# A change to a kernel

A Trainium2 kernel in raw Bass. Each change is traced through the code before it is run; then its result is given, and at the end why.

## The inputs

The reference program's inputs, by name, type and shape:

~~~text
x: float32 [4, 512, 512]
ctx_2048: float32 [4, 1024, 512]
mask_BxS2_bf1: bool [4, 1024]
L0_attn_wq_comp: float32 [512, 128]
L0_attn_wq_up: float32 [128, 2048]
L0_attn_wk: float32 [512, 128]
L0_attn_wv: float32 [512, 128]
L0_attn_q_norm_w: float32 [128]
L0_attn_k_norm_w: float32 [128]
L0_attn_sink_logit: float32 [16]
L0_attn_out_w1: float32 [4, 512, 512]
L0_attn_out_w2: float32 [2048, 512]
L0_xattn_Wq: float32 [512, 512]
L0_xattn_Wk: float32 [512, 128]
L0_xattn_Wv: float32 [512, 128]
L0_xattn_Wo: float32 [512, 512]
L0_ffn_w_gate: float32 [2048, 512]
L0_ffn_w_up: float32 [2048, 512]
L0_ffn_w_down: float32 [512, 2048]
~~~

## The kernel

This version passes the check below. Parts that the changes do not touch are left out, as marked.

~~~python
import concourse.bass as bass
from concourse import mybir
from contextlib import ExitStack
F32 = mybir.dt.float32
F32R = mybir.dt.float32r
BF16 = mybir.dt.bfloat16
U8 = mybir.dt.uint8
U32 = mybir.dt.uint32
ALU = mybir.AluOpType
ACT = mybir.ActivationFunctionType
AXX = mybir.AxisListType.X
P = 128
B, T, D = 4, 512, 512
DC = D // P
TILES = B * T // P
# ... lines 16 to 19 left out
STEPS = TILES * GROUPS
# ... lines 21 to 25 left out
F = 2048
FFN_CHUNKS = 24
MAGIC = 1.5 * 2.0 ** 23
# ... lines 29 to 37 left out
class CrossFetch:
    def __init__(self, nc, stack, shared, ctx_t, wq, wk, wv):
        def sem(name):
            return stack.enter_context(nc.semaphore("x_" + name))
# ... lines 42 to 61 left out
def decoder_layer(nc, ins, out):
# ... lines 63 to 66 left out
    with ExitStack() as stack:
        shared = stack.enter_context(nc.sbuf_tensor("shared", [P, 9216], F32))
        ident = stack.enter_context(nc.sbuf_tensor("ident", [P, P], F32))
        ident_bf = stack.enter_context(nc.sbuf_tensor("ident_bf", [P, P], BF16))
# ... lines 71 to 80 left out
        phase_self_attention(nc, ins["x"].rearrange("b t d -> (b t) d"), x1, ins["L0_attn_wq_comp"], ins["L0_attn_wq_up"],
                             ins["L0_attn_wk"], ins["L0_attn_wv"], ins["L0_attn_q_norm_w"], ins["L0_attn_k_norm_w"],
                             ins["L0_attn_sink_logit"], ins["L0_attn_out_w1"], ins["L0_attn_out_w2"],
                             ins["c_rope"], ins["c_window"], ins["c_ident"], shared, w_mean, ident, ident_bf, rows, x1_stored,
# ... lines 85 to 88 left out
        phase_feed_forward(nc, x2, out.rearrange("b t d -> (b t) d"), ins["c_had"], shared, ident, ident_bf, x2_stored, w_mean,
                           ffn_quant, ffn_in, ffn_x, ffn_x_in, hq_first, first_max)
def phase_self_attention(nc, x_rows, x1_rows, wq_comp, wq_up, wk, wv, q_norm_w, k_norm_w, sink,
                         w1t, w2, c_rope, c_window, c_ident, shared, w_mean, ident, ident_bf, rows, x1_stored, ffn_w, ffn_quant, ffn_total, fetch):
    with ExitStack() as stack:
        def sb(name, shape, dt=F32):
            return stack.enter_context(nc.sbuf_tensor("a_" + name, shape, dt))
        def ps(name, shape=(P, 512)):
            return stack.enter_context(nc.psum_tensor("a_" + name, list(shape), F32))
        sems = []
        def sem(name):
            sems.append(stack.enter_context(nc.semaphore("a_" + name)))
            return sems[-1]
# ... lines 102 to 218 left out
        def tile_of(c, ahead):
            return (c + ahead) // 4 if (c + ahead) % 4 == 0 and 0 <= (c + ahead) // 4 < TILES else None
# ... lines 221 to 244 left out
        def _(sp):
# ... lines 246 to 291 left out
            for c in range(STEPS + 4):
# ... lines 293 to 307 left out
                if c == 57:
                    sp.wait_ge(qckT_made, TILES)
                    fetch.late(sp, x1_rows)
                if c % 4 == 3 and 0 <= (c - 7) // 4 < TILES:
# ... lines 312 to 314 left out
                    if t + XR1 < TILES:
                        load_x(t + XR1)
        @block.scalar
        def _(act):
# ... lines 319 to 328 left out
            act.activation(ident_bf[:, :], ident[:, :], ACT.Copy).then_inc(round_ready, 1)
# ... lines 330 to 333 left out
            for c in CS:
# ... lines 335 to 367 left out
                if 0 <= c - 24 < FFN_CHUNKS:
# ... lines 369 to 371 left out
                    act.activation(f_raw[:, k % 2, :], f_raw[:, k % 2, :], ACT.Copy, scale=f_scale[:, k // 8:k // 8 + 1], bias=MAGIC)\
# ... lines 373 to 412 left out
        def _(dve):
            dve.memset(half_neg[:, :], -0.5).then_inc(const_ready, 1)
            dve.memset(f_clip[:, :], MAGIC + 1.0).then_inc(const_ready, 1)
            dve.wait_ge(const_in, 96)
            dve.tensor_tensor(out=qk_w[:, :], in0=norm_w[:, 0, :], in1=norm_w[:, 1, :], op=ALU.mult).then_inc(const_ready, 1)
            dve.tensor_scalar(neg_sinks[:, :], sinks[:, :], -1.0, None, ALU.mult).then_inc(const_ready, 1)
            dve.wait_ge(const_ready, 4)
            def split_part(m):
                dve.wait_ge(part_hi_ready, m + 1)
                dve.tensor_tensor(out=parts[m][2], in0=raw_part(m), in1=parts[m][1].bitcast(F32), op=ALU.subtract)\
                    .then_inc(part_lo_ready, 1)
            for c in CS:
                t = tile_of(c, 9)
                if t is not None:
# ... lines 427 to 431 left out
                    dve.tensor_scalar(ln_var[:, :], mv[:, 1:2], EPS_LN, None, ALU.add).then_inc(var_ready, 1)
                t = tile_of(c, 8)
                if t is not None:
                    dve.wait_ge(rstd_ready, t + 1)
                    dve.tensor_scalar(ln_bias[:, :], mv[:, 0:1], ln_rstd[:, :], -1.0, ALU.mult, ALU.mult).then_inc(bias_ready, 1)
                for m in {-7: (0, 1, 2), -4: (3, 4), -3: (5, 6)}.get(c, ()):
                    split_part(m)
                if 0 <= c - 25 < FFN_CHUNKS:
                    k = c - 25
                    dve.wait_ge(f_clip_ready, k + 1)
                    dve.tensor_scalar(f_quant[:, k % 4, :], f_quant[:, k % 4, :], 2.0, 1.0, ALU.min, ALU.subtract).then_inc(f_quant_ready, 1)
                t = tile_of(c, 6)
                if t is not None:
                    dve.wait_ge(hT_hi_ready, t + 1)
                    dve.tensor_tensor(out=hT_lo[:, :, :], in0=ps_front[:, :].rearrange("p (a b) -> p a b", a=DC),
                                      in1=hT_hi[:, :, :].bitcast(F32), op=ALU.subtract).then_inc(hT_lo_ready, 1)
                t = tile_of(c, 5)
                if t is not None:
                    dve.wait_ge(k_ss_ready, t + 1)
                    dve.tensor_scalar(k_ss[:, 1:2], k_ss[:, 0:1], 1.0 / P, EPS_RMS, ALU.mult, ALU.add).then_inc(k_eps_ready, 1)
                t = tile_of(c, 3)
                if t is not None:
                    dve.wait_ge(qckT_hi_ready, 2 * t + 2)
                    dve.tensor_tensor(out=qcT_lo[:, t % 2, :], in0=ps_front[:, 0:P], in1=qcT_hi[:, t % 2, :].bitcast(F32),
                                      op=ALU.subtract).then_inc(qckT_lo_ready, 1)
                    cols = slice(t % TPB * P, t % TPB * P + P)
                    dve.tensor_tensor(out=kT_lo[:, cols], in0=ps_front[:, P:2 * P], in1=kT_hi[:, cols].bitcast(F32),
                                      op=ALU.subtract).then_inc(qckT_lo_ready, 1)
                if c % 4 == 3 and 0 <= (c - 7) // 4 < TILES:
# ... lines 461 to 464 left out
                    dve.tensor_tensor(out=x1[:, t % 2, :], in0=ps_out[:, :], in1=xt[:, t % XR1, :], op=ALU.add).then_inc(x1_ready, 1)
                for m in merged_heads(c):
                    dve.wait_ge(w12_hi_ready, m + 1)
                    dve.tensor_tensor(out=w12_lo[:, m, :], in0=merge_bank(m), in1=w12_hi[:, m, :].bitcast(F32), op=ALU.subtract)\
                        .then_inc(w12_lo_ready, 1)
                if 0 <= c < STEPS:
# ... lines 471 to 478 left out
                    for j in range(G1):
                        dve.tensor_scalar(neg_max[:, c % 2, j:j + 1], s_max[:, c % 2, j:j + 1], neg_r[:, c % 4, j:j + 1],
                                          neg_sinks[:, G1 * g + j:G1 * g + j + 1], ALU.mult, ALU.min).then_inc(neg_max_ready, 1)
                if 0 <= c - 2 < STEPS:
                    k = c - 2
                    dve.wait_ge(aT_hi_ready, k + 1)
                    dve.tensor_tensor(out=aT_lo[:, k % 2, :], in0=ps_a[:, :], in1=aT_hi[:, k % 2, :].bitcast(F32), op=ALU.subtract)\
                        .then_inc(aT_lo_ready, 1)
                if 0 <= c + 1 < STEPS:
                    k = c + 1
                    dve.wait_ge(q_r_ready, k + 1)
                    dve.tensor_scalar(neg_r[:, k % 4, :], q_r[:, k % 4, :], -1.0, None, ALU.mult).then_inc(neg_r_ready, 1)
                    dve.wait_ge(qT_hi_ready, k + 1)
                    dve.tensor_tensor(out=qT_lo[:, k % 2], in0=ps_qT[:, :].rearrange("p (a b) -> p a b", a=G1),
                                      in1=qT_hi[:, k % 2].bitcast(F32), op=ALU.subtract).then_inc(qT_lo_ready, 1)
                if 0 <= c - 1 < STEPS:
# ... lines 495 to 498 left out
                    dve.tensor_tensor(out=pT_own[:, :].rearrange("p (a b) -> p a b", a=G1), in0=ps_pT[:, :].rearrange("p (a b) -> p a b", a=G1),
                                      in1=own_part, op=ALU.mult).then_inc(pT_own_ready, 1)
                    if len(blocks(k // 4)) == 2:
                        dve.tensor_tensor(out=pT_prev[:, :].rearrange("p (a b) -> p a b", a=G1), in0=ps_pT[:, :].rearrange("p (a b) -> p a b", a=G1),
                                          in1=prev_part, op=ALU.mult).then_inc(pT_prev_ready, 1)
                if 0 <= c + 2 < STEPS:
                    k = c + 2
                    dve.wait_ge(q_sq_ready, k + 1)
                    dve.tensor_reduce(out=q_ss[:, k % 2, :], in_=q_sq[:, :, :], axis=AXX, op=ALU.add).then_inc(q_ss_ready, 1)
                    dve.wait_ge(q_ss_ready, k + 1)
                    dve.tensor_scalar(q_ss[:, k % 2, :], q_ss[:, k % 2, :], P * EPS_RMS, None, ALU.add).then_inc(q_eps_ready, 1)
                    if 0 <= c < FFN_CHUNKS:
                        dve.wait_ge(f_abs_in[c % 4], 16 * (c // 4 + 1))
                        dve.tensor_reduce(out=f_part[:, c:c + 1], in_=f_abs[:, c % 4, :], axis=AXX, op=ALU.add,
                                          apply_absolute_value=True).then_inc(f_part_ready, 1)
                    if c in (8, 16, 24):
                        m = c // 8 - 1
                        dve.wait_ge(f_part_ready, 8 * m + 8)
                        dve.tensor_reduce(out=f_sum[:, m:m + 1], in_=f_part[:, 8 * m:8 * m + 8], axis=AXX, op=ALU.add).then_inc(f_sum_ready, 1)
                    if c in (14, 22, 30):
                        m = c // 8 - 1
                        dve.wait_ge(f_all_in, 16 * (m + 1))
                        dve.tensor_reduce(out=f_total[:, m:m + 1], in_=f_all[:, m, :], axis=AXX, op=ALU.add).then_inc(f_total_ready, 1)
                        dve.wait_ge(f_total_ready, m + 1)
                        dve.tensor_scalar(w_mean[:, m:m + 1], f_total[:, m:m + 1], 1.0 / (D * F), EPS_Q, ALU.mult, ALU.max)\
# ... lines 524 to 530 left out
        def _(pool):
            pool.wait_ge(const_ready, 4)
            pool.wait_ge(const_in, 96)
            def rotate(x, tmp, n4, heads, mul_ready, count, rope_ready):
# ... lines 535 to 537 left out
                pool.tensor_tensor(out=tmp[:, :, 0, :], in0=x[:, :, 0:ROT], in1=cos, op=ALU.mult).then_inc(mul_ready, 1)
                pool.tensor_tensor(out=tmp[:, :, 1, 0:32], in0=x[:, :, 32:64], in1=nsin, op=ALU.mult).then_inc(mul_ready, 1)
                pool.tensor_tensor(out=tmp[:, :, 1, 32:64], in0=x[:, :, 0:32], in1=psin, op=ALU.mult).then_inc(mul_ready, 1)
                pool.wait_ge(mul_ready, count)
                pool.tensor_tensor(out=x[:, :, 0:ROT], in0=tmp[:, :, 0, :], in1=tmp[:, :, 1, :], op=ALU.add).then_inc(rope_ready, 1)
            for c in CS:
# ... lines 544 to 547 left out
                if 0 <= c + 2 < STEPS:
# ... lines 549 to 552 left out
                    pool.tensor_tensor(out=q_sq[:, :, :], in0=q[:, k % 2], in1=q[:, k % 2], op=ALU.mult).then_inc(q_sq_ready, 1)
# ... lines 554 to 556 left out
                if t is not None:
# ... lines 558 to 562 left out
                    pool.tensor_tensor(out=qck[:, P:], in0=qck[:, P:], in1=qk_w[:, :], op=ALU.mult).then_inc(k_w_ready, 1)
                if 0 <= c < STEPS:
                    g = c % 4
                    pool.wait_ge(neg_max_ready, 4 * c + 4)
                    pool.tensor_tensor(out=sink_arg[:, c % 2, :], in0=neg_max[:, c % 2, :], in1=sinks[:, G1 * g:G1 * g + G1],
                                       op=ALU.add).then_inc(sink_arg_ready, 1)
                    pool.wait_ge(sink_exp_ready, c + 1)
                    pool.wait_ge(exp_ready, 4 * c + 4)
                    pool.tensor_tensor(out=den[:, c % 2, :], in0=row_sum[:, c % 2, :], in1=sink_exp[:, c % 2, :], op=ALU.add)\
                        .then_inc(den_ready, 1)
                    pool.wait_ge(inv_ready, c + 1)
                    pool.tensor_tensor(out=p[:, c % 2, :, :], in0=p[:, c % 2, :, :],
                                       in1=inv_den[:, c % 2, :].unsqueeze(2).to_broadcast([P, G1, P]), op=ALU.mult).then_inc(p_ready, 1)
# ... lines 576 to 730 left out
def phase_cross_attention(nc, x1_rows, x2_rows, ctx_t, mask, wo, c_slopes, c_slope_cols, c_key_rows, c_max_rows, shared, ident, rows, x1_stored,
                          x2_stored, fetch, ffn_quant, ffn_in, ffn_x, ffn_x_in, hq_first, first_max):
    with ExitStack() as stack:
        def sb(name, shape, dt=F32):
            return stack.enter_context(nc.sbuf_tensor("x_" + name, shape, dt))
        def ps(name, shape):
            return stack.enter_context(nc.psum_tensor("x_" + name, list(shape), F32))
        sems = []
        def sem(name):
            sems.append(stack.enter_context(nc.semaphore("x_" + name)))
            return sems[-1]
# ... lines 742 to 830 left out
        def jobs_until(name, part, batch):
            return finished.index((name, part, batch)) + 1
# ... lines 833 to 845 left out
        def _(sp):
# ... lines 847 to 895 left out
            for j in range(2):
                sp.wait_ge(x1_stored[j], 16 * (TILES // 2))
# ... lines 898 to 958 left out
        def _(act):
# ... lines 960 to 975 left out
            def evacuate(name, i, b):
# ... lines 977 to 982 left out
                if name == "Q":
                    if b and i == 0:
                        act.wait_ge(q_spread[3], queries_spread(3, b - 1))
                    elif b or i == 3:
# ... lines 987 to 1005 left out
            for i in range(TPB):
                act.wait_ge(first_norm_made, i + 1)
                bank = (ps_a[:, 0, :], ps_a[:, 1, :], ps_o[0][:, :], ps_o[1][:, :])[i]
                act.activation(hT[:, :, i * P:(i + 1) * P], bank.rearrange("p (c n) -> p c n", c=DC), ACT.Copy)\
# ... lines 1010 to 1023 left out
            for c, r in UNITS:
# ... lines 1025 to 1057 left out
                if (c, r) == (HEADS, 0):
                    act.wait_ge(first_max_ready, 3)
                    act.activation(first_row, first_row, ACT.Copy, scale=first_max[:, 2:3], bias=MAGIC).then_inc(first_round_ready, 1)
# ... lines 1061 to 1063 left out
                if work:
# ... lines 1065 to 1067 left out
                    elif r < 2:
# ... lines 1069 to 1071 left out
        def _(dve):
            dve.memset(half_neg[:, :], -0.5).then_inc(half_ready, 1)
            dve.memset(eps[:, :], EPS_LN).then_inc(half_ready, 1)
            dve.memset(clip_bias[:, :], MAGIC + QB - 1.0).then_inc(half_ready, 1)
# ... lines 1076 to 1081 left out
            def biases(b):
                dve.wait_ge(rstd_ready, b + 1)
                for i in range(TPB):
                    dve.tensor_scalar(ln_bias[:, i:i + 1], mv[:, i, 0:1], ln_rstd[:, i:i + 1], -1.0, ALU.mult, ALU.mult)\
                        .then_inc(bias_ready, 1)
            def first_mask_to_row():
                dve.wait_ge(mask_in, 16)
                for j in range(2):
                    dve.tensor_scalar(mask_row[32 * j:32 * j + 1, :], mask_u8[32 * j:32 * j + 1, j * 512:(j + 1) * 512],
                                       MASKED, MASKED, ALU.mult, ALU.subtract).then_inc(mask_ready, 1)
# ... lines 1092 to 1094 left out
            def evacuate(name, i, b):
                done = jobs_until(name, i, b)
                dve.wait_ge(job_made, done)
                if name == "K":
                    dve.wait_ge(job_hi_ready, highs_until[(name, i, b)])
                    cols = slice(i * 512, (i + 1) * 512)
                    dve.tensor_tensor(out=k_lo[:, cols], in0=ps_j[:, :], in1=k_hi[:, cols].bitcast(F32), op=ALU.subtract)\
                        .then_inc(job_read, 1)
                if name == "Q":
                    dve.wait_ge(job_hi_ready, highs_until[(name, i, b)])
                    dve.scalar_tensor_tensor(out=q_lo[:, :], in0=ps_j[:, :], scalar=QSCALE, in1=q_hi[:, :].bitcast(F32),
                                             op0=ALU.mult, op1=ALU.subtract).then_inc(job_read, 1)
                if name == "V":
                    dve.wait_ge(job_hi_ready, highs_until[(name, i, b)])
                    at = V[:, b % 2, 4 * i:4 * i + 4, :, :]
                    dve.tensor_tensor(out=at[:, :, :, DH:2 * DH],
                                      in0=ps_j[:, :].rearrange("p (t g d) -> p t g d", g=GX, d=DH),
                                      in1=at[:, :, :, 0:DH].bitcast(F32), op=ALU.subtract).then_inc(job_read, 1)
                if name == "out":
                    residual(ps_j, TPB * b + i)
            def residual(bank, k):
                dve.wait_ge(res_in[k % 3], 16 * (k // 3 + 1))
                dve.tensor_tensor(out=x1t[:, k % 3, :], in0=bank[:, :], in1=x1t[:, k % 3, :], op=ALU.add).then_inc(job_read, 1)
            def last_residual(bank, i):
# ... lines 1119 to 1123 left out
                dve.tensor_tensor(out=last_rows(i), in0=bank, in1=last_rows(i), op=ALU.add).then_inc(job_read, 1)
# ... lines 1125 to 1135 left out
            def numerator(k):
                j, G = k % HPG, k // HPG
                dve.wait_ge(o_copied, k + 1)
                dve.tensor_tensor(out=num[j * DH:(j + 1) * DH, G % 2, :], in0=ps_o[k % 2][0:DH, :], in1=pv_lo, op=ALU.add)\
                    .then_inc(num_ready, 1)
            def inverse(G, k):
                if k == 0:
                    dve.wait_ge(den_copied, HPG * (G + 1))
                part = den[:, G % 2, k * P:(k + 1) * P]
                dve.reciprocal(part, part).then_inc(inv_ready, 1)
# ... lines 1146 to 1150 left out
            def first_k(i):
# ... lines 1152 to 1154 left out
                dve.tensor_tensor(out=k_lo[:, cols], in0=ps_b[:, i, :], in1=k_hi[:, cols].bitcast(F32), op=ALU.subtract)\
# ... lines 1156 to 1169 left out
            def first_q_lo(i):
                hi, lo = q_stage(i, 0)
                dve.wait_ge(first_q_hi_ready, i + 1)
                dve.scalar_tensor_tensor(out=lo, in0=(ps_j[:, :], ps_x[:, :])[i], scalar=QSCALE, in1=hi.bitcast(F32),
                                         op0=ALU.mult, op1=ALU.subtract).then_inc(first_q_ready, 1)
            dve.wait_ge(first_q_made, 1)
            for j in range(2):
                dve.wait_ge(first_heads_hi_ready, j + 1)
                dve.scalar_tensor_tensor(out=Q[2 * DH:3 * DH, j, :], in0=ps_j[j * DH:(j + 1) * DH, :], scalar=QSCALE,
                                         in1=Q[0:DH, j, :].bitcast(F32), op0=ALU.mult, op1=ALU.subtract).then_inc(first_heads_lo_ready, 1)
            first_q_lo(0)
            for c, r in UNITS:
# ... lines 1182 to 1198 left out
                if r == 2 and 0 <= c + 1 < HEADS:
                    dve.wait_ge(max_made, c + 2)
                    dve.tensor_tensor(out=Q[ROWS:ROWS + 7, (c + 1) % HX, :].rearrange("a (j n) -> a j n", j=TPB),
                                      in0=ps_x[0:7, 0:P].unsqueeze(1).to_broadcast([7, TPB, P]),
                                      in1=max_places.rearrange("a (j n) -> a j n", j=TPB), op=ALU.mult).then_inc(max_row_ready, 1)
# ... lines 1204 to 1209 left out
                if c == HEADS - 1 and r >= 2:
# ... lines 1211 to 1213 left out
                    dve.tensor_tensor(out=p_lo[:, v % 3, blocks], in0=p[:, v % 3, blocks], in1=p_hi[:, r, blocks].bitcast(F32), op=ALU.subtract)\
# ... lines 1215 to 1222 left out
                if (c, r) == (HEADS - 2, 0):
                    dve.wait_ge(first_rstd_ready, 1)
                    dve.tensor_scalar(ln_bias[:, 0:1], mv[:, 0, 0:1], ln_rstd[:, 0:1], -1.0, ALU.mult, ALU.mult).then_inc(first_bias_ready, 1)
                if (c, r) == (HEADS - 1, 2):
# ... lines 1227 to 1230 left out
                    dve.tensor_scalar(first_max[:, 1:2], first_max[:, 0:1], EPS_Q, 1.0 / QB, ALU.max, ALU.mult).then_inc(first_max_ready, 1)
# ... lines 1232 to 1249 left out
        def _(pool):
            def deviations(b):
                pool.wait_ge(mv_ready, TPB * (b + 1))
                pool.tensor_tensor(out=ln_var[:, :], in0=mv[:, :, 1], in1=eps[:, :], op=ALU.add).then_inc(var_ready, 1)
                pool.wait_ge(var_ready, b + 1)
                pool.tensor_tensor(out=ln_rstd[:, :], in0=ln_var[:, :], in1=half_neg[:, :], op=ALU.pow).then_inc(rstd_ready, 1)
            def normalise(G):
# ... lines 1257 to 1260 left out
                pool.tensor_tensor(out=aT[:, G % (GX + 1), :], in0=num[:, G % 2, :], in1=den[:, G % 2, :], op=ALU.mult).then_inc(aT_ready, 1)
# ... lines 1262 to 1271 left out
            for c, r in UNITS:
                v, b, hh = 4 * c + r, c // HX, c % HX
                if 0 <= c < HEADS and v != 4 * HEADS - 2:
# ... lines 1275 to 1280 left out
                    pool.tensor_tensor(out=p_lo[:, v % 3, blocks], in0=p[:, v % 3, blocks], in1=p_hi[:, r, blocks].bitcast(F32), op=ALU.subtract)\
# ... lines 1282 to 1286 left out
                if (c, r) == (HEADS - 3, 1):
                    pool.wait_ge(first_mv_ready, 1)
                    pool.tensor_tensor(out=ln_var[:, 0:1], in0=mv[:, 0, 1:2], in1=eps[:, 0:1], op=ALU.add).then_inc(first_var_ready, 1)
# ... lines 1290 to 1293 left out
            G = HEADS // HPG - 1
            pool.wait_ge(num_ready, HEADS)
            pool.wait_ge(job_made, jobs_until("out", 3, (G - GX - 1) // GX))
            for k in range(TPB):
                cols = slice(k * P, (k + 1) * P)
                pool.wait_ge(inv_ready, 4 * G + k + 1)
                pool.tensor_tensor(out=aT[:, G % (GX + 1), cols], in0=num[:, G % 2, cols], in1=den[:, G % 2, cols], op=ALU.mult).then_inc(aT_ready, 1)
        @block.tensor
        def _(pe):
# ... lines 1303 to 1328 left out
            for i in range(TPB):
                bank = (ps_a[:, 0, :], ps_a[:, 1, :], ps_o[0][:, :], ps_o[1][:, :])[i]
                pe.wait_ge(h_ready, i + 1)
                for a in range(DC):
                    last = pe.transpose(bank[:, a * P:(a + 1) * P], xt[:, i, a * P:(a + 1) * P], ident[:, :])
# ... lines 1334 to 1345 left out
            for c, r in UNITS:
# ... lines 1347 to 1395 left out
                if 0 <= w < 4 * HEADS:
# ... lines 1397 to 1406 left out
                    bank = ps_o[kw % 2]
                    if w < 4 * HEADS - 2:
                        pe.wait_ge(lo_ready, w + 1)
                    elif w == 4 * HEADS - 2:
# ... lines 1411 to 1414 left out
                    for j in range(2):
                        vs = V[:, bw % 2, 2 * rw + j, gw, :]
                        pe.matmul(bank[0:ROWS, :], vs, p_hi[:, rw, j], start=(rw == 0 and j == 0), stop=False)
                        last = pe.matmul(bank[0:ROWS, :], vs, p_lo[:, w % 3, j], start=False, stop=(rw == 3 and j == 1))
# ... lines 1419 to 1430 left out
                for k, i in last_out.get((c, r), ()):
                    G = GX * (B - 1) + k
# ... lines 1433 to 1451 left out
            G = HEADS // HPG - 1
# ... lines 1453 to 1456 left out
QB = 128.0
HB = 256
XR = 8
NQ = TILES * 4
def phase_feed_forward(nc, x2_rows, out_rows, c_had, shared, ident, ident_bf, x2_stored, w_mean, ffn_quant, ffn_in, ffn_x, ffn_x_in, hq_first, first_max):
    with ExitStack() as stack:
        def sb(name, shape, dt=F32):
            return stack.enter_context(nc.sbuf_tensor("f_" + name, shape, dt))
        def ps(name, shape, dt=F32):
            return stack.enter_context(nc.psum_tensor("f_" + name, list(shape), dt))
        sems = []
        def sem(name):
            sems.append(stack.enter_context(nc.semaphore("f_" + name)))
            return sems[-1]
# ... lines 1471 to 1473 left out
        wg = shared[:, 0:4096].bitcast(BF16).rearrange("p (c n) -> p c n", c=DC)
        wu = shared[:, 4096:8192].bitcast(BF16).rearrange("p (c n) -> p c n", c=DC)
        wd = sb("wd", [P, FC, D], BF16)
        warm = sb("warm", [P, 1])
        x_rest = sb("x_rest", [P, XR - 2, D])
        xt = ffn_x + [x_rest[:, j, :] for j in range(XR - 2)]
        y_out = sb("y_out", [P, 2, D])
        stats = sb("stats", [P, 6])
        mv = sb("mv", [P, 2])
        ln_var = sb("ln_var", [P, 1])
        ln_rstd = sb("ln_rstd", [P, 1])
        ln_bias = sb("ln_bias", [P, 1])
        h = sb("h", [P, D])
        h_max = sb("h_max", [P, 3])
        hr = sb("hr", [P, D])
        clip_bias = sb("clip_bias", [P, 1])
        hq = sb("hq", [P, D], BF16)
        gate_scale = sb("gate_scale", [P, 2])
        up_scale = sb("up_scale", [P, 4, 2])
        hqT = sb("hqT", [P, 2, DC, P], BF16)
        gate = sb("gate", [P, 2, 512])
        f = sb("f", [P, 2, F])
        fC = sb("fC", [P, 1024])
        fB = sb("fB", [P, 3, F])
        zr = sb("zr", [P, 2, F])
        fA = sb("fA", [P, F])
        fT_hi = sb("fT_hi", [P, 2, 4, P], F32R)
        fT_lo = sb("fT_lo", [P, 2, 4, P], F32R)
        z_half = sb("z_half", [P, 2])
        z_max = sb("z_max", [P, 4])
        z_deq = sb("z_deq", [P, 4])
        zq = sb("zq", [P, F], BF16)
        zqT = sb("zqT", [P, 2, 8, P], BF16)
        ps_g = ps("ps_g", (P, 512))
        ps_u = ps("ps_u", (P, 512))
        ps_t = [ps(f"ps_t{k}", (P, 512)) for k in range(2)]
# ... lines 1510 to 1515 stand in the diff
        const_ready, had_ready = sem("const_ready"), sem("had_ready")
        stats_ready, mv_ready, var_ready, rstd_ready, ln_bias_ready, h_ready, h_max_ready = (
            sem(n) for n in ("stats_ready", "mv_ready", "var_ready", "rstd_ready", "ln_bias_ready", "h_ready",
                             "h_max_ready"))
        hr_ready, hq_ready, hqT_made, hqT_ready, scale_ready = (
            sem(n) for n in ("hr_ready", "hq_ready", "hqT_made", "hqT_ready", "scale_ready"))
        gate_ready, up_ready, silu_ready, f_ready, fC_ready, fA_ready, fB_ready = (
            sem(n) for n in ("gate_ready", "up_ready", "silu_ready", "f_ready", "fC_ready", "fA_ready", "fB_ready"))
        fT_made, fT_hi_ready, fT_lo_ready, z_made, zr_ready, z_half_ready, z_max_ready = (
            sem(n) for n in ("fT_made", "fT_hi_ready", "fT_lo_ready", "z_made", "zr_ready", "z_half_ready",
                             "z_max_ready"))
        z_round_ready, zq_ready, zqT_made, zqT_ready, down_ready, out_ready = (
            sem(n) for n in ("z_round_ready", "zq_ready", "zqT_made", "zqT_ready", "down_ready", "out_ready"))
        steps = range(-1, NQ + 22)
# ... lines 1530 to 1535 stand in the diff
                eng.wait_ge(fA_ready, 4 * n + q)
            a = f[:, n % 2, q * 512:(q + 2) * 512].rearrange("p (u s n) -> p u s n", u=2, s=2)
            o = fC[:, :].rearrange("p (u s n) -> p u s n", u=2, s=2)
            eng.tensor_tensor(out=o[:, :, 0, :], in0=a[:, :, 0, :], in1=a[:, :, 1, :], op=ALU.add).then_inc(fC_ready, 1)
            eng.tensor_tensor(out=o[:, :, 1, :], in0=a[:, :, 0, :], in1=a[:, :, 1, :], op=ALU.subtract).then_inc(fC_ready, 1)
            eng.wait_ge(fC_ready, 4 * n + q + 2)
            if n >= 1:
                eng.wait_ge(fB_ready, 2 * n)
            eng.tensor_tensor(out=fA[:, q * 512:(q + 1) * 512], in0=fC[:, 0:512], in1=fC[:, 512:], op=ALU.add).then_inc(fA_ready, 1)
            eng.tensor_tensor(out=fA[:, (q + 1) * 512:(q + 2) * 512], in0=fC[:, 0:512], in1=fC[:, 512:], op=ALU.subtract)\
                .then_inc(fA_ready, 1)
        def between_halves(eng, n, half):
            eng.wait_ge(fA_ready, 4 * (n + 1))
            if n >= 3:
                eng.wait_ge(fT_made, 4 * (n - 2))
            eng.tensor_tensor(out=fB[:, n % 3, half * 1024:(half + 1) * 1024], in0=fA[:, 0:1024], in1=fA[:, 1024:],
                               op=ALU.subtract if half else ALU.add).then_inc(fB_ready, 1)
        stack.callback(clear_semaphores, nc, sems + ffn_in + ffn_x_in + x2_stored)
        block = stack.enter_context(nc.Block())
        @block.sync
        def _(sp):
            for n in range(2, XR):
                sp.dma_start(xt[n], x2_rows[n * P:(n + 1) * P, :]).then_inc(x_in[n], 16)
            sp.dma_start(wd[:, :, :], ffn_quant[2].rearrange("p (c n) -> p c n", c=FC)).then_inc(ffn_in[2], 16)
            for n in range(TILES):
                sp.wait_ge(out_ready, n + 1)
                sp.dma_start(out_rows[n * P:(n + 1) * P, :], y_out[:, n % 2, :]).then_inc(stored[n % 2], 16)
                if n + XR < TILES:
                    if n + XR > TPB * (B - 1):
                        sp.wait_ge(x2_stored[(n + XR) % 3], 16 * 5)
                    sp.dma_start(xt[n % XR], x2_rows[(n + XR) * P:(n + XR + 1) * P, :]).then_inc(x_in[n % XR], 16)
            for j in range(2):
                sp.wait_ge(stored[j], 16 * (TILES // 2))
        @block.scalar
        def _(act):
            act.dma_start(had_raw[:, :, :], c_had.rearrange("p (a n) -> p a n", a=2)).then_inc(had_in, 16)
            act.wait_ge(const_ready, 2)
            act.activation(warm[:, :], half_neg[:, :], ACT.Silu)
            def quantise(m, half):
                part = zr[:, m % 2, half * 1024:(half + 1) * 1024]
                act.activation(part, part, ACT.Copy, scale=z_max[:, 3:4], bias=MAGIC).then_inc(z_round_ready, 1)
                act.wait_ge(z_round_ready, 2 * m + half + 1)
                if m >= 1:
                    act.wait_ge(zqT_made, 2 * (m - 1) + half + 1)
                act.activation(zq[:, half * 1024:(half + 1) * 1024], part, ACT.Relu, scale=-1.0, bias=clip_bias[:, :])\
                    .then_inc(zq_ready, 1)
            for c in steps:
                i, n = c % 4, c // 4
                if c == 5:
                    act.wait_ge(had_in, 16)
                    act.activation(had[:, :, :], had_raw[:, :, :], ACT.Copy).then_inc(had_ready, 1)
                if quarter(c, 10):
                    act.wait_ge(fT_made, c - 9)
                    if quarter(c, 12):
# ... lines 1590 to 1596 stand in the diff
                        act.wait_ge(down_ready, 4 * (m - 1) + 2)
                    act.activation(zqT[:, 0], ps_q[:, :, :], ACT.Copy, bias=1.0 - QB).then_inc(zqT_ready, 1)
                if quarter(c, 0):
                    act.wait_ge(gate_ready, c + 1)
                    act.wait_ge(scale_ready, 3 * (n + 1))
                    if c >= 2:
                        act.wait_ge(f_ready, c - 1)
                    act.activation(gate[:, c % 2, :], ps_g[:, :], ACT.Silu, scale=gate_scale[:, n % 2:n % 2 + 1])\
                        .then_inc(silu_ready, 1)
                if i == 1 and 1 <= n + 1 < TILES:
                    m = n + 1
                    act.wait_ge(ln_bias_ready, m)
                    if m >= 2:
                        act.wait_ge(h_max_ready, 3 * (m - 1))
                    act.activation(h[:, :], xt[m % XR], ACT.Identity, scale=ln_rstd[:, :], bias=ln_bias[:, :])\
                        .then_inc(h_ready, 1)
                if i == 2 and 1 <= n + 1 < TILES:
                    m = n + 1
                    act.wait_ge(h_max_ready, 3 * m)
                    act.wait_ge(h_ready, m)
                    act.activation(hr[:, :], h[:, :], ACT.Copy, scale=h_max[:, 2:3], bias=MAGIC).then_inc(hr_ready, 1)
                    act.wait_ge(hr_ready, m)
# ... lines 1619 to 1625 stand in the diff
                    act.wait_ge(z_made, c - 10)
                    if m >= 2:
                        act.wait_ge(zq_ready, 2 * (m - 1))
                    act.activation(zr[:, m % 2, j * 512:(j + 1) * 512], ps_z[c % 2][:, :], ACT.Copy).then_inc(zr_ready, 1)
                if i == 3 and quarter(c, 15):
                    m = (c - 15) // 4
                    act.wait_ge(zr_ready, 4 * (m + 1))
                    act.wait_ge(z_max_ready, 4 * (m + 1))
                    quantise(m, 0)
        @block.vector
# ... lines 1636 to 1643 stand in the diff
                    if m >= 2:
                        dve.wait_ge(stored[m % 2], 16 * (m // 2))
                    dve.scalar_tensor_tensor(out=y_out[:, m % 2, :], in0=ps_d[:, :], scalar=z_deq[:, m % 4:m % 4 + 1],
                                             in1=xt[m % XR], op0=ALU.mult, op1=ALU.add).then_inc(out_ready, 1)
                if i == 0 and n in range(TILES):
                    if n >= 2:
                        dve.wait_ge(silu_ready, 4 * (n - 1))
                    row_max = h_max[:, 1:2] if n else first_max[:, 1:2]
                    dve.tensor_scalar(gate_scale[:, n % 2:n % 2 + 1], row_max, w_mean[:, 0:1], None, ALU.mult)\
                        .then_inc(scale_ready, 1)
                    dve.tensor_scalar(up_scale[:, n % 4, 0:1], row_max, w_mean[:, 1:2], F ** -0.5, ALU.mult, ALU.mult)\
                        .then_inc(scale_ready, 1)
                    dve.wait_ge(scale_ready, 3 * n + 2)
                    dve.tensor_scalar(up_scale[:, n % 4, 1:2], up_scale[:, n % 4, 0:1], QB, None, ALU.mult)\
                        .then_inc(scale_ready, 1)
                if i == 1 and quarter(c, 13) or i == 3 and quarter(c, 15):
                    m, half = (c - 13) // 4, i // 2
                    dve.wait_ge(zr_ready, 4 * m + 2 * half + 2)
                    dve.tensor_reduce(out=z_half[:, half:half + 1], in_=zr[:, m % 2, half * 1024:(half + 1) * 1024], axis=AXX,
                                      op=ALU.max, apply_absolute_value=True).then_inc(z_half_ready, 1)
                    if half:
                        dve.wait_ge(z_half_ready, 2 * m + 2)
                        dve.tensor_scalar(z_max[:, 0:1], z_half[:, 0:1], z_half[:, 1:2], up_scale[:, m % 4, 0:1], ALU.max, ALU.mult)\
                            .then_inc(z_max_ready, 1)
                        dve.wait_ge(z_max_ready, 4 * m + 1)
                        dve.tensor_scalar(z_max[:, 1:2], z_max[:, 0:1], EPS_Q, None, ALU.max).then_inc(z_max_ready, 1)
                        dve.wait_ge(z_max_ready, 4 * m + 2)
                        dve.reciprocal(z_max[:, 2:3], z_max[:, 1:2]).then_inc(z_max_ready, 1)
                        dve.wait_ge(z_max_ready, 4 * m + 3)
                        if m >= 1:
                            dve.wait_ge(z_round_ready, 2 * m)
# ... lines 1675 to 1680 stand in the diff
                    between_halves(dve, n - 1, 0)
                    between_halves(dve, n - 1, 1)
                if i == 2 and quarter(c, 18):
                    m = (c - 18) // 4
# ... lines 1685 to 1691 stand in the diff
                        dve.wait_ge(z_made, c - 11)
                    dve.tensor_tensor(out=fT_lo[:, c % 2], in0=ps_t[c % 2][:, :].rearrange("p (a n) -> p a n", a=4),
                                      in1=fT_hi[:, c % 2].bitcast(F32), op=ALU.subtract).then_inc(fT_lo_ready, 1)
                if i == 1 and 1 <= n + 1 < TILES:
                    m = n + 1
                    dve.wait_ge(rstd_ready, m)
                    dve.tensor_scalar(ln_bias[:, :], mv[:, 0:1], ln_rstd[:, :], -1.0, ALU.mult, ALU.mult).then_inc(ln_bias_ready, 1)
                if i == 2 and 1 <= n + 1 < TILES:
                    m = n + 1
                    dve.wait_ge(h_ready, m)
                    dve.tensor_reduce(out=h_max[:, 0:1], in_=h[:, :], axis=AXX, op=ALU.max, apply_absolute_value=True)\
                        .then_inc(h_max_ready, 1)
                    dve.wait_ge(h_max_ready, 3 * m - 2)
                    dve.tensor_scalar(h_max[:, 1:2], h_max[:, 0:1], EPS_Q, 1.0 / QB, ALU.max, ALU.mult).then_inc(h_max_ready, 1)
                    dve.wait_ge(h_max_ready, 3 * m - 1)
                    dve.reciprocal(h_max[:, 2:3], h_max[:, 1:2]).then_inc(h_max_ready, 1)
                if i == 3 and 0 <= n + 1 < TILES:
                    m = n + 1
                    dve.wait_ge(hqT_made, m + 1)
                    if m >= 2:
                        dve.wait_ge(up_ready, 4 * (m - 1))
                    dve.tensor_scalar(hqT[:, m % 2], ps_q[:, 0:DC, :], 1.0 - QB, None, ALU.add).then_inc(hqT_ready, 1)
                if i == 3 and n + 2 < TILES:
                    m = n + 2
                    dve.wait_ge(x_in[m % XR], 16 * (m // XR + 1))
                    dve.bn_stats(out=stats[:, :], in_=xt[m % XR]).then_inc(stats_ready, 1)
                    dve.wait_ge(stats_ready, m)
                    dve.bn_aggr(out=mv[:, :], in_=stats[:, :]).then_inc(mv_ready, 1)
                    dve.wait_ge(mv_ready, m)
                    dve.tensor_scalar(ln_var[:, :], mv[:, 1:2], EPS_LN, None, ALU.add).then_inc(var_ready, 1)
                if quarter(c, 0):
                    dve.wait_ge(up_ready, c + 1)
                    dve.wait_ge(silu_ready, c + 1)
                    if n >= 2:
                        dve.wait_ge(fC_ready, 4 * (n - 2) + 2 * (i // 2) + 2)
                    dve.tensor_tensor(out=f[:, n % 2, i * 512:(i + 1) * 512], in0=ps_u[:, :], in1=gate[:, c % 2, :], op=ALU.mult)\
                        .then_inc(f_ready, 1)
        @block.gpsimd
        def _(pool):
            pool.wait_ge(const_ready, 2)
            for c in steps:
                i, n = c % 4, c // 4
                if i == 0 and 1 <= n + 1 < TILES:
                    pool.wait_ge(var_ready, n + 1)
                    pool.tensor_tensor(out=ln_rstd[:, :], in0=ln_var[:, :], in1=half_neg[:, :], op=ALU.pow).then_inc(rstd_ready, 1)
                if i == 0 and quarter(c, 4) and n - 1 not in VECTOR_TILES:
                    between_quarters(pool, n - 1, 2)
                if i == 1 and quarter(c, 5) and n - 1 not in VECTOR_TILES:
                    between_halves(pool, n - 1, 0)
                    between_halves(pool, n - 1, 1)
                if i == 2 and quarter(c, 2):
                    between_quarters(pool, n, 0)
        @block.tensor
        def _(pe):
            for c in steps:
# ... lines 1747 to 1750 left out
                if quarter(c, 10):
                    m, j = quarter(c, 10)
                    pe.wait_ge(fB_ready, 2 * m + j // 2 + 1)
                    if quarter(c, 12):
                        pe.wait_ge(fT_lo_ready, c - 11)
                    for a in range(4):
                        last = pe.transpose(ps_t[c % 2][:, a * P:(a + 1) * P], fB[:, m % 3, (4 * j + a) * P:(4 * j + a + 1) * P],
                                            ident[:, :])
                    last.then_inc(fT_made, 1)
                if i == 3 and 0 <= n + 1 < TILES:
                    m = n + 1
                    if m:
                        pe.wait_ge(hq_ready, m)
                    if m >= 5:
                        pe.wait_ge(zqT_ready, 2 * (m - 4))
                    for a in range(DC):
                        last = pe.transpose(ps_q[:, a, :], (hq if m else hq_first)[:, a * P:(a + 1) * P], ident_bf[:, :])
                    last.then_inc(hqT_made, 1)
                if quarter(c, 0):
                    pe.wait_ge(hqT_ready, n + 1)
                    cols = slice(i * 512, (i + 1) * 512)
                    if c >= 1:
                        pe.wait_ge(silu_ready, c)
                    for k in range(DC):
                        last = pe.matmul(ps_g[:, :], hqT[:, n % 2, k, :], wg[:, k, cols], start=(k == 0), stop=(k == DC - 1))
                    last.then_inc(gate_ready, 1)
                    if c >= 1:
                        pe.wait_ge(f_ready, c)
                    for k in range(DC):
                        last = pe.matmul(ps_u[:, :], hqT[:, n % 2, k, :], wu[:, k, cols], start=(k == 0), stop=(k == DC - 1))
                    last.then_inc(up_ready, 1)
                if quarter(c, 11):
                    k = c - 11
                    pe.wait_ge(fT_lo_ready, k + 1)
                    if k == 0:
                        pe.wait_ge(had_ready, 1)
                    if k >= 2:
                        pe.wait_ge(zr_ready, k - 1)
                    for s in range(2):
                        for part in (fT_hi, fT_lo):
                            for a in range(2):
                                last = pe.matmul(ps_z[c % 2][:, s * HB:(s + 1) * HB], part[:, (c - 1) % 2, 2 * s + a, :], had[:, a, :],
                                                 start=(part is fT_hi and a == 0), stop=(part is fT_lo and a == 1))
                    last.then_inc(z_made, 1)
                if i == 0 and quarter(c, 16) or i == 1 and quarter(c, 17):
                    m = n - 4
# ... lines 1797 to 1806 stand in the diff
                    pe.wait_ge(zqT_ready, 2 * m + j // 2 + 1)
                    if m == 0 and j == 0:
                        pe.wait_ge(ffn_in[2], 16)
                    if j == 0 and m >= 1:
                        pe.wait_ge(out_ready, m)
                    for a in range(4):
                        last = pe.matmul(ps_d[:, :], zqT[:, j // 2, 4 * (j % 2) + a, :], wd[:, 4 * j + a, :],
                                         start=(j == 0 and a == 0), stop=(j == 3 and a == 3))
                    last.then_inc(down_ready, 1)
def shape_constants():
    import numpy as np
    f = np.float32
    inv = f(1.0) / f(10000.0) ** (np.arange(0, ROT, 2, dtype=f) / f(ROT))
    ang = np.arange(T, dtype=f)[:, None] * inv[None, :].astype(f)
    cos, sin = np.cos(ang).astype(f), np.sin(ang).astype(f)
    rope = np.stack([cos, cos, -sin, sin], axis=1)
    q, j = np.arange(P)[:, None], np.arange(P)[None, :]
    window = np.concatenate([np.where(j > q, 0, BIG), np.where(j <= q, 0, BIG), j >= q, j < q], axis=1).astype(f)
    m = (f(2.0 ** (-8.0 / HX)) ** np.arange(1, HX + 1, dtype=f)).astype(f)
    m_hi = (m.view(np.uint32) & np.uint32(0xFFFFF000)).view(f)
    slopes = np.stack([m_hi, m - m_hi, np.ones_like(m)] + 4 * [np.zeros_like(m)])
    last = np.arange(S, dtype=f) - (S - 1)
    key_rows = np.stack([last, last, np.zeros_like(last)] + 4 * [-np.ones_like(last)])
    max_rows = np.concatenate([np.ones((3, T), dtype=f), np.repeat(np.eye(TPB, dtype=f), P, axis=1)])
    had = np.ones((1, 1), dtype=f)
    for _ in range(8):
        had = np.block([[had, had], [had, -had]])
    had = np.ascontiguousarray(had.reshape(2, P, HB).transpose(1, 0, 2)).reshape(P, 2 * HB)
    return {"c_had": had, "c_slopes": slopes, "c_key_rows": key_rows, "c_max_rows": max_rows,
            "c_slope_cols": np.ascontiguousarray(slopes[0:4].T).reshape(1, -1), "c_rope": np.ascontiguousarray(rope), "c_window": window, "c_ident": np.eye(P, dtype=f)}
def kernel(**inputs):
    import numpy as np
    import concourse.bacc as bacc
    from concourse.bass_utils import run_bass_kernel_spmd
    axes = {"ctx_2048": (0, 2, 1), "L0_attn_out_w1": (0, 2, 1), "L0_ffn_w_gate": (1, 0), "L0_ffn_w_up": (1, 0),
            "L0_ffn_w_down": (1, 0)}
# ... lines 1843 to 1853 left out
~~~

## The check

Each version is built for the chip and then run in the instruction-level simulator with its race detector on. The run must end, and the outputs must be finite and agree with the reference within bounds. A version can fail by a data race, a semaphore race, a deadlock, NaN or inf, wrong values, a read of memory that it has not written, or a refusal by the build. The simulator fills memory that was never written with NaN and refuses most reads of bytes that still belong to an earlier tile. The race detector takes semaphore waits and drains, with what follows from them, as order. Queue order serves between TensorE's matmuls and transposes, except in the row-tile case below; on another engine it does not order a compute instruction's write after an earlier compute instruction's read, whatever the distance. It also counts as data races, when nothing orders them, two engines on one PSUM bank and 32-partition quadrant, reads included; two matmuls from different row tiles of one tiling mode into one bank and quadrant; and two Pool instructions in which different Q7 cores both read or both write the same 16 partitions, the cores being counted from each operand's start partition. A wait on an engine's compute instruction covers its earlier compute instructions. Most reads of SBUF or PSUM bytes last written under another tensor's name are refused, padding included.

## Change 1, to the kernel above

~~~diff
--- before.py
+++ after.py
@@ -1510,6 +1510,7 @@
         ps_z = [ps(f"ps_z{k}", (P, 512)) for k in range(2)]
         ps_q = ps("ps_q", (P, 8, P), BF16)
         ps_d = ps("ps_d", (P, 512))
+        ps_last = ps_g[:, :].bitcast(BF16).rearrange("p (a n) -> p a n", a=8)
         had_in = sem("had_in")
         x_in = ffn_x_in + [sem(f"x_in{j}") for j in range(2, XR)]
         stored = [sem(f"stored{j}") for j in range(2)]
@@ -1530,6 +1531,8 @@
         def quarter(c, lag):
             return divmod(c - lag, 4) if 0 <= c - lag < NQ else None
         VECTOR_TILES = (0, TILES - 1)
+        LAST = TILES - 4
+        VECTOR_HALVES = tuple(range(LAST, TILES))
         def between_quarters(eng, n, q):
             eng.wait_ge(f_ready, 4 * n + q + 2)
             if n or q:
@@ -1590,7 +1593,7 @@
                         act.wait_ge(z_made, c - 11)
                     act.activation(fT_hi[:, c % 2], ps_t[c % 2][:, :].rearrange("p (a n) -> p a n", a=4), ACT.Copy)\
                         .then_inc(fT_hi_ready, 1)
-                if i == 1 and quarter(c, 17):
+                if i == 1 and quarter(c, 17) and (c - 17) // 4 < LAST:
                     m = (c - 17) // 4
                     act.wait_ge(zqT_made, 2 * m + 1)
                     if m >= 1:
@@ -1619,7 +1622,7 @@
                     if m >= 2:
                         act.wait_ge(hqT_made, m)
                     act.activation(hq[:, :], hr[:, :], ACT.Relu, scale=-1.0, bias=clip_bias[:, :]).then_inc(hq_ready, 1)
-                if i == 0 and quarter(c, 16):
+                if i == 0 and quarter(c, 16) and (c - 16) // 4 not in VECTOR_HALVES:
                     quantise((c - 16) // 4, 1)
                 if quarter(c, 11):
                     m, j = quarter(c, 11)
@@ -1636,8 +1639,20 @@
         def _(dve):
             dve.memset(half_neg[:, :], -0.5).then_inc(const_ready, 1)
             dve.memset(clip_bias[:, :], MAGIC + QB - 1.0).then_inc(const_ready, 1)
+            def quantise(m):
+                part = zr[:, m % 2, 1024:2048]
+                dve.wait_ge(z_max_ready, 4 * (m + 1))
+                dve.tensor_scalar(part, part, z_max[:, 3:4], MAGIC, ALU.mult, ALU.add).then_inc(z_round_ready, 1)
+                dve.wait_ge(z_round_ready, 2 * m + 2)
+                dve.wait_ge(zqT_made, 2 * m)
+                dve.tensor_scalar(zq[:, 1024:2048], part, MAGIC + QB - 1.0, 0.0, ALU.subtract, ALU.min).then_inc(zq_ready, 1)
             for c in steps:
                 i, n = c % 4, c // 4
+                if i == 1 and quarter(c, 17) and (c - 17) // 4 >= LAST:
+                    m = (c - 17) // 4
+                    dve.wait_ge(zqT_made, 2 * m + 1)
+                    dve.wait_ge(down_ready, 4 * (m - 1) + 2)
+                    dve.tensor_scalar(zqT[:, 0], ps_q[:, :, :], 1.0 - QB, None, ALU.add).then_inc(zqT_ready, 1)
                 if i == 1 and quarter(c, 21):
                     m = (c - 21) // 4
                     dve.wait_ge(down_ready, 4 * (m + 1))
@@ -1675,6 +1690,8 @@
                         dve.tensor_scalar(z_max[:, 3:4], z_max[:, 2:3], up_scale[:, m % 4, 1:2], None, ALU.mult)\
                             .then_inc(z_max_ready, 1)
                         dve.tensor_scalar(z_deq[:, m % 4:m % 4 + 1], z_max[:, 1:2], w_mean[:, 2:3], 1.0 / QB, ALU.mult, ALU.mult)
+                if i == 0 and quarter(c, 16) and (c - 16) // 4 in VECTOR_HALVES:
+                    quantise((c - 16) // 4)
                 if i == 0 and quarter(c, 4) and n - 1 in VECTOR_TILES:
                     between_quarters(dve, n - 1, 2)
                 if i == 1 and quarter(c, 5) and n - 1 in VECTOR_TILES:
@@ -1685,7 +1702,11 @@
                     dve.wait_ge(zqT_made, 2 * m + 2)
                     if m >= 1:
                         dve.wait_ge(down_ready, 4 * m)
-                    dve.tensor_scalar(zqT[:, 1], ps_q[:, :, :], 1.0 - QB, None, ALU.add).then_inc(zqT_ready, 1)
+                    if m in VECTOR_HALVES:
+                        dve.tensor_scalar(zqT[:, 1], ps_last, -1.0, 1.0 - QB, ALU.mult, ALU.add).then_inc(zqT_ready, 1)
+                    else:
+                        dve.tensor_scalar(zqT[:, 1], ps_last if m >= LAST else ps_q[:, :, :], 1.0 - QB, None, ALU.add)\
+                            .then_inc(zqT_ready, 1)
                 if quarter(c, 10):
                     dve.wait_ge(fT_hi_ready, c - 9)
                     if quarter(c, 12):
@@ -1797,10 +1818,13 @@
                     pe.wait_ge(zq_ready, 2 * m + i + 1)
                     if i == 0:
                         pe.wait_ge(hqT_ready, min(n + 1, TILES))
+                    elif m < LAST:
+                        pe.wait_ge(zqT_ready, 2 * m + 1)
                     else:
-                        pe.wait_ge(zqT_ready, 2 * m + 1)
+                        pe.wait_ge(silu_ready, NQ)
+                    bank = ps_last if i and m >= LAST else ps_q
                     for a in range(8):
-                        last = pe.transpose(ps_q[:, a, :], zq[:, (8 * i + a) * P:(8 * i + a + 1) * P], ident_bf[:, :])
+                        last = pe.transpose(bank[:, a, :], zq[:, (8 * i + a) * P:(8 * i + a + 1) * P], ident_bf[:, :])
                     last.then_inc(zqT_made, 1)
                 if quarter(c, 17):
                     m, j = quarter(c, 17)
~~~

### Trace

1. Hunks in order.
 - `ps_last`: a BF16 view `p (a n)` of `ps_g`, shape [128, 8, 128].
 - `LAST = TILES - 4`, `VECTOR_HALVES`. With B*T/P = 16 tiles, LAST = 12, the set is 12 to 15, and NQ = 64.
 - ACT drops the `zqT[:, 0]` copy for m >= 12.
 - ACT drops `quantise(m, 1)` for m in 12 to 15.
 - DVE gains `quantise(m)` (zr, zq, `z_round_ready`, `zq_ready`) and the `zqT[:, 0]` copy for m >= 12.
 - DVE calls `quantise` at c = 4m+16, after the z_max block.
 - DVE reads `ps_last` with factor -1 for `zqT[:, 1]` in those tiles.
 - PE half 1 for m >= 12 waits `silu_ready` 64 instead of `zqT_ready` 2m+1, and writes `ps_last`.

2. Is the view legal? 512 fp32 are 2 KiB, or 1024 bf16, which is 8 x 128. A transpose writes the input dtype uncast, and zq is BF16. Each transpose output is a contiguous run of 128 at an even start, so the pairing rule for 2-byte transposes in the Trainium skill's PSUM page holds. DVE may read bf16 from PSUM, and zqT is in SBUF. All fits.

3. Is `ps_g` free when half 1 of tile 12 (c = 65) is written? The last gate matmul is at c = 63, and its reader is the ACT Silu that increments `silu_ready` to 64. `pe.wait_ge(silu_ready, NQ)` closes both the reuse and the bank conflict. ACT reaches that Silu through `gate_ready` 64, `scale_ready` 48 and `f_ready` 62, all from steps at or before 63, so no cycle appears.

4. Is `ps_last` overwritten while DVE still reads it? For tile 13, PE writes at c = 69. At c = 67 PE ran the down matmul j = 2 of tile 12, behind `pe.wait_ge(zqT_ready, 2 * m + j // 2 + 1)` = 26. The 26th increment is the DVE read of `ps_last` for tile 12. The same wait covers 25, the read of `ps_q`, before the c = 68 transpose into `ps_q`. For the last tile, 15, the j = 2 wait of tile 14 at c = 75 gives 30 before c = 77. Closed.

5. Are `zqT_ready` increments ordered, now that PE no longer waits 2m+1 before half 1? For m >= 12 both come from DVE, at c = 4m+17 and 4m+18. The 24th, tile 11's half 1, is DVE's as well, and its 23rd, by ACT, precedes it through PE's retained wait for m < 12. DVE's reuse of `zqT[:, 0]` waits `down_ready` 4(m-1)+2, after the j = 0, 1 matmuls of the previous tile. Those counters hold.

6. Are the values right? Let r be the rounded integer. ACT gave relu(127 - r). DVE gives min(r - 127, 0), which is the negative. Then `-1.0, 1.0 - QB, ALU.mult, ALU.add` gives (127 - r) - 127 = -r, and the ACT form gives -r too. Integers up to about 254 are exact in bf16. Two roundings instead of one fused one can alter r only near ties. Only half 1 is negated, and only `zqT[:, 1]` applies -1. No value fault.

7. zq and zr reuse. DVE waits `zqT_made` 2m before writing the upper half of zq, so tile m-1's transposes are done. ACT refilling zr for tile 14 waits `zq_ready` 26 at c = 67, before its own `quantise(13, 0)`. A total of 26 needs both increments of tile 12, so that wait is sound.

8. Now `z_round_ready` and `zq_ready`, which gain a second incrementing engine. Does anything order ACT's half 0 against DVE's half 1? Take m = 12. After tile 11 both counters stand at 24. At c = 63 DVE makes z_max, bringing `z_max_ready` to 52. ACT, at the end of step 63, waits 52, issues its round of half 0 with `z_round_ready` +1, then waits `2 * m + half + 1` = 25. DVE's `quantise(12)` at c = 64 waits `z_max_ready` 52 (its own) and issues its round with `z_round_ready` +1.

9. Does an intervening DVE wait imply that ACT's round is complete? Later in DVE step 63 come `fT_hi_ready` 54 and `silu_ready` 64. ACT makes those increments in its step 63 before the trailing `quantise(m, 0)`. The step-64 wait on `fT_hi_ready` 55 stands after the `quantise` call in the DVE body. At c = 64 the blocks ahead of the call do not apply: i is 0, and n = 16 is outside `range(TILES)`. So the two rounds are unordered. ACT's wait for 25 can be met by DVE's increment, with ACT's own round still in flight. ACT's Relu would then read `part` while the round still writes it. Program order alone is no cover: the wait exists for that read after write.

10. The same gap on `zq_ready`. DVE's `dve.wait_ge(z_round_ready, 2 * m + 2)` = 26 needs both rounds, but not ACT's Relu, which follows the round. `zqT_made` 24 belongs to tile 11. DVE's `zq_ready` +1 may thus arrive before ACT's. PE at c = 64 has `pe.wait_ge(zq_ready, 2 * m + i + 1)` = 25 for half 0, written by ACT. DVE's increment for half 1 can satisfy it, and PE would transpose `zq[:, 0:1024]` before ACT has written it. Its other wait there, `hqT_ready` 16, says nothing about zq. In the old code both halves came from one ACT queue, so each count named one instruction.

11. Other waits on these counters: DVE's `z_round_ready` 2m before rewriting `z_max[:, 3:4]` needs every earlier round, so it is total and safe. The 26 in DVE's quantise is total also. Only the odd thresholds, 25 through 31, are ambiguous.

12. Weighing: operands, bank reuse and signs hold. The fault is two unordered increments from ACT and DVE on one semaphore with an intermediate threshold, first at ACT's `z_round_ready` wait for 25, then at PE's `zq_ready` wait for 25. The ambiguity exists on every schedule; an actual early read of zr or zq follows only on some. The forecast is a semaphore race, with a data race on those bytes as the second possibility.

Verdict before the run: it fails with a semaphore race (chance of passing: 5 in 100).

### Result

The version failed with a semaphore race.

~~~text
SemaphoreRace: Activation (I-18387) waits for semaphore $150 f_z_round_ready >= 25, which can be met by DVE (I-19475) (incremented it to 25) and also by Activation (I-18385) (incremented it to 26): on hardware the wait may pass after either.
~~~

## Why change 1 failed

Another version passed the same check. Against the failing version:

~~~diff
--- before.py
+++ after.py
@@ -1525,6 +1525,7 @@
         fT_made, fT_hi_ready, fT_lo_ready, z_made, zr_ready, z_half_ready, z_max_ready = (
             sem(n) for n in ("fT_made", "fT_hi_ready", "fT_lo_ready", "z_made", "zr_ready", "z_half_ready",
                              "z_max_ready"))
+        half_round_ready, half_zq_ready = sem("half_round_ready"), sem("half_zq_ready")
         z_round_ready, zq_ready, zqT_made, zqT_ready, down_ready, out_ready = (
             sem(n) for n in ("z_round_ready", "zq_ready", "zqT_made", "zqT_ready", "down_ready", "out_ready"))
         steps = range(-1, NQ + 22)
@@ -1533,6 +1534,10 @@
         VECTOR_TILES = (0, TILES - 1)
         LAST = TILES - 4
         VECTOR_HALVES = tuple(range(LAST, TILES))
+        def own_halves(m):
+            return 2 * m - len([k for k in VECTOR_HALVES if k < m])
+        def vector_halves(m):
+            return len([k for k in VECTOR_HALVES if k < m])
         def between_quarters(eng, n, q):
             eng.wait_ge(f_ready, 4 * n + q + 2)
             if n or q:
@@ -1577,7 +1582,7 @@
             def quantise(m, half):
                 part = zr[:, m % 2, half * 1024:(half + 1) * 1024]
                 act.activation(part, part, ACT.Copy, scale=z_max[:, 3:4], bias=MAGIC).then_inc(z_round_ready, 1)
-                act.wait_ge(z_round_ready, 2 * m + half + 1)
+                act.wait_ge(z_round_ready, own_halves(m) + half + 1)
                 if m >= 1:
                     act.wait_ge(zqT_made, 2 * (m - 1) + half + 1)
                 act.activation(zq[:, half * 1024:(half + 1) * 1024], part, ACT.Relu, scale=-1.0, bias=clip_bias[:, :])\
@@ -1628,7 +1633,9 @@
                     m, j = quarter(c, 11)
                     act.wait_ge(z_made, c - 10)
                     if m >= 2:
-                        act.wait_ge(zq_ready, 2 * (m - 1))
+                        act.wait_ge(zq_ready, own_halves(m - 1))
+                    if m - 2 in VECTOR_HALVES:
+                        act.wait_ge(half_zq_ready, vector_halves(m - 1))
                     act.activation(zr[:, m % 2, j * 512:(j + 1) * 512], ps_z[c % 2][:, :], ACT.Copy).then_inc(zr_ready, 1)
                 if i == 3 and quarter(c, 15):
                     m = (c - 15) // 4
@@ -1642,10 +1649,10 @@
             def quantise(m):
                 part = zr[:, m % 2, 1024:2048]
                 dve.wait_ge(z_max_ready, 4 * (m + 1))
-                dve.tensor_scalar(part, part, z_max[:, 3:4], MAGIC, ALU.mult, ALU.add).then_inc(z_round_ready, 1)
-                dve.wait_ge(z_round_ready, 2 * m + 2)
+                dve.tensor_scalar(part, part, z_max[:, 3:4], MAGIC, ALU.mult, ALU.add).then_inc(half_round_ready, 1)
+                dve.wait_ge(half_round_ready, vector_halves(m) + 1)
                 dve.wait_ge(zqT_made, 2 * m)
-                dve.tensor_scalar(zq[:, 1024:2048], part, MAGIC + QB - 1.0, 0.0, ALU.subtract, ALU.min).then_inc(zq_ready, 1)
+                dve.tensor_scalar(zq[:, 1024:2048], part, MAGIC + QB - 1.0, 0.0, ALU.subtract, ALU.min).then_inc(half_zq_ready, 1)
             for c in steps:
                 i, n = c % 4, c // 4
                 if i == 1 and quarter(c, 17) and (c - 17) // 4 >= LAST:
@@ -1686,7 +1693,9 @@
                         dve.reciprocal(z_max[:, 2:3], z_max[:, 1:2]).then_inc(z_max_ready, 1)
                         dve.wait_ge(z_max_ready, 4 * m + 3)
                         if m >= 1:
-                            dve.wait_ge(z_round_ready, 2 * m)
+                            dve.wait_ge(z_round_ready, own_halves(m))
+                        if m - 1 in VECTOR_HALVES:
+                            dve.wait_ge(half_round_ready, vector_halves(m))
                         dve.tensor_scalar(z_max[:, 3:4], z_max[:, 2:3], up_scale[:, m % 4, 1:2], None, ALU.mult)\
                             .then_inc(z_max_ready, 1)
                         dve.tensor_scalar(z_deq[:, m % 4:m % 4 + 1], z_max[:, 1:2], w_mean[:, 2:3], 1.0 / QB, ALU.mult, ALU.mult)
@@ -1815,7 +1824,10 @@
                     last.then_inc(z_made, 1)
                 if i == 0 and quarter(c, 16) or i == 1 and quarter(c, 17):
                     m = n - 4
-                    pe.wait_ge(zq_ready, 2 * m + i + 1)
+                    if i and m in VECTOR_HALVES:
+                        pe.wait_ge(half_zq_ready, vector_halves(m) + 1)
+                    else:
+                        pe.wait_ge(zq_ready, own_halves(m) + i + 1)
                     if i == 0:
                         pe.wait_ge(hqT_ready, min(n + 1, TILES))
                     elif m < LAST:
~~~

The change makes DVE a second incrementer of `z_round_ready`. Before tile 12 the count is 24. ACT's `quantise(12, 0)` issues its round with +1 and its Relu waits `2 * m + half + 1` = 25. DVE's `quantise(12)` needs only its own `z_max_ready` 52, then adds +1 from its round of the upper half. Nothing orders the two rounds. The message shows DVE's I-19475 making 25 and Activation's I-18385 making 26, so I-18387 can pass before its own half is rounded. The deciding rule is behind the message: an increment that a wait did not count, and that could stand in for one that it counted, must be ordered after the wait or after the increments that it counted.

The repair cures it. DVE's round now increments `half_round_ready`, and ACT waits `own_halves(m) + half + 1`, still 25 for tile 12 but counting only ACT's rounds. The z_max rewrite waits on both counters. `zq_ready` is split likewise, with `half_zq_ready`.

A chip could be harmed (not run). An early Relu could read unrounded `zr`: the Trainium skill's VectorE page measured same-engine reads without a semaphore going stale, a ScalarE accumulator output used as `scale` among them. PE's `zq_ready` wait for 25 had the same gap across engines. In the passing kernel every increment of both came from ACT's `quantise`.

The trace in hindsight. Steps 8 and 9 decided it: they named the counter, the threshold 25 and the two rounds, and found no DVE wait between z_max and `quantise` that covers ACT's round. The recount gives 24 after tile 11, `z_max_ready` 52, `fT_hi_ready` 54 and 55, as written. The result settles the `z_round_ready` doubt. The second fault, in step 10, PE's `zq_ready` wait for 25, was not reported, likely because the first stopped the run. The passing version lacks it: DVE increments `half_zq_ready`, and PE's half 0 waits `own_halves(12) + 0 + 1` = 25, from ACT alone. Operands, `ps_last` reuse and signs, steps 2 to 6, stand unchanged in the version that passed.

To carry over. When part of a job moves to another engine but keeps incrementing the same semaphore, check each wait at an intermediate count: unless the other engine's increment is ordered after the wait or after the increments that the wait counts, it can meet the wait.
